# A change to a kernel

A Trainium2 kernel in raw Bass. Each change is traced through the code before it is run; then its result is given, and at the end why.

## The inputs

The reference program's inputs, by name, type and shape:

~~~text
x: float32 [8, 128, 512]
ctx_4096: float32 [8, 128, 512]
mask_Bx1x4096_ff1: float32 [8, 1, 512]
L0_xattn_Wq: float32 [64, 128]
L0_xattn_bq: float32 [64]
L0_xattn_Wk: float32 [64, 128]
L0_xattn_bk: float32 [64]
L0_xattn_Wv: float32 [64, 128]
L0_xattn_bv: float32 [64]
L0_xattn_Wo: float32 [128, 64]
L0_xattn_bo: float32 [128]
L0_ffn_gate_w: float32 [16, 512]
L0_ffn_bias: float32 [16]
L0_ffn_Wg: float32 [16, 256, 512]
L0_ffn_Wu: float32 [16, 256, 512]
L0_ffn_Wd: float32 [16, 512, 256]
L0_ffn_Sg: float32 [256, 512]
L0_ffn_Su: float32 [256, 512]
L0_ffn_Sd: float32 [512, 256]
L1_xattn_Wq: float32 [512, 512]
L1_xattn_bq: float32 [512]
L1_xattn_Wk: float32 [512, 512]
L1_xattn_bk: float32 [512]
L1_ffn_W: float32 [512, 512]
L1_ffn_bias: float32 [512]
L1_ffn_calib_min: float32 [512]
L1_ffn_calib_max: float32 [512]
L2_xattn_Wq: float32 [512, 512]
L2_xattn_Wk: float32 [512, 128]
L2_xattn_Wv: float32 [512, 128]
L2_xattn_Wo: float32 [512, 512]
L2_ffn_A: float32 [8, 16, 512]
L2_ffn_B: float32 [8, 512, 16]
L2_ffn_Wr: float32 [8, 512]
L2_ffn_br: float32 [8]
L3_ffn_gate_w: float32 [512, 8]
L3_ffn_up_w: float32 [512, 1024]
L3_ffn_down_w: float32 [1024, 512]
L3_ffn_fc1_w: float32 [512, 256]
L3_ffn_fc2_w: float32 [256, 512]
L3_ffn_expert_w: float32 [256, 256]
L3_ffn_ln_gamma: float32 [512]
L3_ffn_ln_beta: float32 [512]
~~~

## The kernel

This version passes the check below. Parts that the changes do not touch are left out, as marked.

~~~python
import concourse.bass as bass
from concourse import mybir
from contextlib import ExitStack
F32 = mybir.dt.float32
F32R = mybir.dt.float32r
BF16 = mybir.dt.bfloat16
ALU = mybir.AluOpType
ACT = mybir.ActivationFunctionType
AX = mybir.AxisListType
P = 128
B = 8
D = 512
NC = D // P
T = B * P
HALVES = 2
HB = B // HALVES
HT = HB * P
# ... lines 18 to 20 left out
class Core:
    def __init__(self, nc, ctx, dram):
# ... lines 23 to 29 left out
        self.rs = [ctx.enter_context(nc.sbuf_tensor(f"rstd_{i}", [P, B], F32)) for i in range(2)]
# ... lines 31 to 34 left out
    def sem(self, name):
        self.sems.append(self.nc.alloc_semaphore(name=name))
        return self.sems[-1]
# ... lines 38 to 44 left out
    def mean(self, b):
        return self.mv[1 - self.next][:, b, 0:1]
    def means(self):
        return self.mv[1 - self.next][:, :, 0]
    def rstd(self, b):
        return self.rs[1 - self.next][:, b:b + 1]
# ... lines 51 to 59 left out
class Norm:
    def __init__(self, core, scope, name, stat=None, mv=None, rs=None):
        self.core = core
# ... lines 63 to 81 left out
    def mean(self, b):
        return self.mv[:, b, 0:1]
    def rstd(self, b):
        return self.rs[:, b:b + 1]
# ... lines 86 to 88 left out
    def dve(self, dve, b):
        self.stats(dve, b, self.core.x[:, b, :])
# ... lines 91 to 94 left out
class NormTurned:
    def __init__(self, core, scope, name, hi, lo, bank=0, rows=2):
        self.core, self.hi, self.lo, self.first_bank, self.rows = core, hi, lo, bank, rows
        self.xn = sbuf(core.nc, scope, f"{name}_turn_xn", [P, rows, D])
        self.xn_ready = core.sem(f"{name}_xn_ready")
        self.turned = core.sem(f"{name}_turned")
        self.hi_ready = core.sem(f"{name}_turned_hi_ready")
        self.lo_ready = core.sem(f"{name}_turned_lo_ready")
# ... lines 103 to 106 left out
    def act(self, act, batches=range(B)):
        for b in batches:
            act.wait_ge(self.turned, b + 1)
            act.copy(self.tile(self.hi, b), self.bank(b)).then_inc(self.hi_ready, 1)
    def pe(self, pe, batches=range(B)):
        for b in batches:
            pe.wait_ge(self.xn_ready, b + 1)
            if b >= 2:
                pe.wait_ge(self.lo_ready, b - 1)
            for c in range(NC):
# ... lines 117 to 129 stand in the diff
                self.rest(dve, b)
    def rest(self, dve, b):
        dve.wait_ge(self.hi_ready, b + 1)
        dve.tensor_tensor(self.tile(self.lo, b), self.bank(b), self.tile(self.hi, b).bitcast(F32),
                          ALU.subtract).then_inc(self.lo_ready, 1)
class Weights:
    def __init__(self, core, name, pieces, stage=None):
        self.core, self.name, self.pieces = core, name, pieces
        self.raw, self.early = (core.raw, 2) if stage is None else (stage, 0)
        self.loaded = [core.sem(f"{name}_loaded_{i}") for i in range(2)]
        self.hi_ready = core.sem(f"{name}_w_hi_ready")
        self.lo_ready = core.sem(f"{name}_w_lo_ready")
    def load(self, sp):
        for i, (src, _, _) in enumerate(self.pieces):
            if i >= 2:
                sp.wait_ge(self.lo_ready, i - 1)
            if i >= self.early:
                sp.dma_start(self.raw[:, i % 2, 0:src.shape[1]], src).then_inc(self.loaded[i % 2], 16)
    def prefetch(self, sp, sources=None):
        sp.wait_ge(self.lo_ready, len(self.pieces))
        self.core.prefetch(sp, self.name, sources)
    def split_hi(self, act, pieces=None):
        for i in range(len(self.pieces)) if pieces is None else pieces:
            src, hi, _ = self.pieces[i]
            if i >= self.early:
                act.wait_ge(self.loaded[i % 2], 16 * ((i - self.early) // 2 + 1))
            act.copy(hi, self.raw[:, i % 2, 0:src.shape[1]]).then_inc(self.hi_ready, 1)
    def first_lo(self, dve):
        src, hi, lo = self.pieces[0]
        dve.wait_ge(self.hi_ready, 1)
        dve.tensor_tensor(lo, self.raw[:, 0, 0:src.shape[1]], hi.bitcast(F32),
                          ALU.subtract).then_inc(self.lo_ready, 1)
    def split_lo(self, pool, pieces=None):
        for i in range(len(self.pieces)) if pieces is None else pieces:
            src, hi, lo = self.pieces[i]
            if i == 1:
                pool.wait_ge(self.lo_ready, 1)
            pool.wait_ge(self.hi_ready, i + 1)
            if lo is None:
                if i:
                    pool.wait_ge(self.lo_ready, i)
                pool.sem_inc(self.lo_ready, 1)
            else:
                pool.tensor_tensor(lo, self.raw[:, i % 2, 0:src.shape[1]], hi.bitcast(F32),
                                   ALU.subtract).then_inc(self.lo_ready, 1)
    def subtract(self, dve, pieces):
        for i in pieces:
            src, hi, lo = self.pieces[i]
            dve.wait_ge(self.hi_ready, i + 1)
            dve.wait_ge(self.lo_ready, i)
            dve.tensor_tensor(lo, self.raw[:, i % 2, 0:src.shape[1]], hi.bitcast(F32),
                              ALU.subtract).then_inc(self.lo_ready, 1)
    def wait(self, pe, i):
        pe.wait_ge(self.lo_ready, i + 1)
# ... lines 184 to 199 left out
def l0_attention(core):
    nc, dram, ps = core.nc, core.dram, core.psum
    scale = float(A0_DH) ** -0.5
    with ExitStack() as lay:
# ... lines 204 to 216 left out
        with ExitStack() as part:
# ... lines 218 to 220 left out
            xn = sbuf(nc, part, "a0_xn", [P, 2, D])
# ... lines 222 to 235 left out
            xn_ready = core.sem("a0_xn_ready")
# ... lines 237 to 280 left out
            with nc.Block(no_gpsimd_drain=True) as block:
# ... lines 282 to 305 left out
                def _(pool):
# ... lines 307 to 324 left out
                    for b in range(B):
# ... lines 326 to 332 left out
                        for g in range(A0_GROUPS):
# ... lines 334 to 337 left out
                            pool.tensor_tensor(k[:, u % 2, :], kf[:, u % 2, :],
                                               k_hi[:, u % 2, :].bitcast(F32),
                                               ALU.subtract).then_inc(k_ready, 1)
                    ahead.pool(pool)
                @block.scalar
                def _(act):
                    act.wait_ge(first_loaded, 16)
                    act.copy(cols[:, :], first_cols).then_inc(cols_ready, 1)
# ... lines 346 to 367 left out
                    def take_out(u):
# ... lines 369 to 371 left out
                        act.copy(osb[:, u % 2, :], ps[:, V_BANK, :]).then_inc(o_ready, 1)
# ... lines 373 to 395 left out
                def _(dve):
                    def normalise(b):
                        dve.wait_ge(first.rstd_ready, b + 1)
                        if b >= 2:
                            dve.wait_ge(proj_done, A0_GROUPS * (b - 1))
                        dve.tensor_scalar(xn[:, b % 2, :], core.x[:, b, :], core.mean(b),
                                          core.rstd(b), ALU.subtract, ALU.mult).then_inc(xn_ready, 1)
                    def stack(u):
# ... lines 404 to 418 left out
                        dve.scalar_tensor_tensor(out=q[:, u % 2, :], in0=ps[:, Q_BANK, :],
                                                 scalar=cols[:, C_BQ + g:C_BQ + g + 1],
                                                 in1=q_lo[:, :].bitcast(F32), op0=ALU.add,
                                                 op1=ALU.subtract).then_inc(q_ready, 1)
# ... lines 423 to 461 left out
                    normalise(0)
# ... lines 463 to 469 left out
                    normalise(1)
# ... lines 471 to 476 left out
                    for u in range(UNITS + 1):
# ... lines 478 to 486 left out
                        if u % 2 == 0 and u // 2 + 2 < B:
                            normalise(u // 2 + 2)
# ... lines 489 to 505 left out
                def _(pe):
                    def project(u):
                        b, g = divmod(u, A0_GROUPS)
                        pe.wait_ge(xn_ready, b + 1)
# ... lines 510 to 638 left out
    core.next = 1 - core.next
    norm = Ahead(core, scope, f"{name}_second")
    core.next = 1 - core.next
    return norm
def l0_ffn(core):
    nc, dram, ps = core.nc, core.dram, core.psum
    with ExitStack() as lay:
        hi = sbuf(nc, lay, "f0_xn_hi", [P, NC, T], F32R)
        lo = sbuf(nc, lay, "f0_xn_lo", [P, NC, T], F32R)
        turned = NormTurned(core, lay, "f0", hi, lo, bank=4, rows=B)
# ... lines 649 to 660 left out
        before = sbuf(nc, lay, "f0_before", [P, 2 * P], BF16)
# ... lines 662 to 729 left out
        gate_hi_ready, gate_lo_ready = core.sem("f0_gate_hi_ready"), core.sem("f0_gate_lo_ready")
# ... lines 731 to 786 left out
        a_xn_ready, a_turned, a_xt_ready = (core.sem(f"a1_{n}") for n in ("xn_ready", "turned", "xt_ready"))
# ... lines 788 to 793 left out
        XT_BANK, JOB_BANK, S_BANK, ET_BANK, A_BANK = 0, 2, 4, 5, 6
        def a_keys(half, m):
            return turned.xn[:, (B - 1 if half == 0 else HB - 1) - m, :]
        with nc.Block(no_gpsimd_drain=True) as block:
            @block.sync
            def _(sp):
# ... lines 800 to 803 left out
                for b in range(B):
                    sp.wait_ge(turned.xn_ready, b + 1)
                    sp.dma_start(dram["f0_xn_rows"][b * P:(b + 1) * P, :], turned.xn[:, b, :])\
                      .then_inc(rows_stored, 16)
                sp.dma_start(dram["f0_xn_rows"][T:T + P, :], turned.xn[:, 0, :]).then_inc(rows_stored, 16)
# ... lines 809 to 875 left out
            def _(act):
                def job(j):
# ... lines 878 to 883 left out
                    if j == 0:
                        act.copy(flat_dn(dn_hi), dn).then_inc(dn_hi_ready, 1)
                    act.wait_ge(z_ready, j + 1)
                    act.copy(z_hi[:, ic, cols], z[:, j % 2, :]).then_inc(z_hi_ready, 1)
# ... lines 888 to 906 left out
                def tile_y(t):
# ... lines 908 to 910 left out
                    act.copy(t_y[:, t % F0_BUFS, :], ps[:, TY_BANK + t % 2, :]).then_inc(t_y_ready, 1)
                def take_joined(c):
                    act.wait_ge(a_joined_done, c + 1)
                    act.copy(a_joined[:, c, :], ps[:, c, :]).then_inc(a_joined_ready, 1)
                def take_keys(n):
# ... lines 916 to 918 left out
                    if m == NC:
                        ins = act.activation(a_row[:, half * HT:(half + 1) * HT], ps[0:1, bank, :], ACT.Identity,
                                             bias=a_vec[0:1, 2 * NC:], scale=1.0)
                    else:
# ... lines 923 to 925 left out
                        ins = act.activation(a_keys(half, m), ps[:, bank, :], ACT.Identity,
                                             bias=a_vec[:, NC + m:NC + m + 1], scale=a_scale)
                    ins.then_inc(a_keys_ready, 1)
# ... lines 929 to 940 left out
                def take_turned(b):
# ... lines 942 to 944 left out
                    act.copy(a_et[:, b % 2, :], ps[:, ET_BANK, 0:P]).then_inc(a_et_ready, 1)
                turned.act(act, range(0, 2))
                act.copy(flat(gu_hi), gu).then_inc(gu_hi_ready, 1)
                act.wait_ge(loaded, 64)
                act.copy(gate_hi[:, :, :], gate[:, :, :]).then_inc(gate_hi_ready, 1)
                turned.act(act, range(2, B))
                for h in range(HALVES):
                    act.wait_ge(logits_done, h + 1)
                    act.copy(logit[:, h * HT:(h + 1) * HT], ps[0:F0_E, LOGITS - h, :]).then_inc(logit_ready, 1)
# ... lines 954 to 987 left out
            def _(pool):
# ... lines 989 to 991 left out
                pool.tensor_tensor(flat(gu_lo), gu, flat(gu_hi).bitcast(F32), ALU.subtract).then_inc(gu_lo_ready, 1)
                for j in range(F0_JOBS):
                    ic, cols = job_place(j)
                    pool.wait_ge(z_hi_ready, j + 1)
                    pool.tensor_tensor(z_lo[:, ic, cols], z[:, j % 2, :], z_hi[:, ic, cols].bitcast(F32),
                                       ALU.subtract).then_inc(z_lo_ready, 1)
                    if j == 0:
                        pool.wait_ge(dn_hi_ready, 1)
                        pool.tensor_tensor(flat_dn(dn_lo), dn, flat_dn(dn_hi).bitcast(F32),
                                           ALU.subtract).then_inc(dn_lo_ready, 1)
# ... lines 1002 to 1033 left out
            def _(dve):
# ... lines 1035 to 1050 left out
                def choose():
# ... lines 1052 to 1054 left out
                    for b in range(B):
                        ins = dve.max(top[:, b, :], score[:, b, :])
                    after(ins)
                    for b in range(B):
                        ins = dve.max_index(top_at[:, b, :], top[:, b, :], score[:, b, :])
# ... lines 1060 to 1111 left out
                def send(b):
# ... lines 1113 to 1119 left out
                    for k in range(F0_TOPK):
                        ins = dve.tensor_scalar(sent[:, b * F0_TOPK + k, 1, :], at_tile[:, b * F0_TOPK + k, :],
                                                float(b * F0_TOPK + k - F0_PICKS), None, ALU.mult)
                    ins.then_inc(sent_ready, 1)
# ... lines 1124 to 1136 left out
                def tile_gu_lo(t):
                    i = dve.value_load(buffer[0:1, t:t + 1], min_val=0, max_val=F0_BUFS - 1)
                    dve.wait_ge(t_gu_hi_ready, t + 1)
                    dve.tensor_tensor(t_gu_lo[t % 2], t_gu[:, bass.ds(i, 1), :, :].rearrange("p i c n -> p (i c n)"),
                                      t_gu_hi[t % 2].bitcast(F32), ALU.subtract).then_inc(t_gu_lo_ready, 1)
                def tile_x_lo(t):
                    dve.wait_ge(t_x_hi_ready, t + 1)
                    dve.tensor_tensor(t_x_lo[:, t % 2, :, :],
                                      ps[:, X_BANK + t % 2, :].rearrange("p (c s) -> p c s", c=NC),
                                      t_x_hi[:, t % 2, :, :].bitcast(F32), ALU.subtract).then_inc(t_x_lo_ready, 1)
# ... lines 1147 to 1165 left out
                def rows(b):
# ... lines 1167 to 1171 left out
                    dve.tensor_scalar(a_xn[:, b % A_XN, :], core.x[:, b, :], ahead.mean(b), ahead.rstd(b),
                                      ALU.subtract, ALU.mult).then_inc(a_xn_ready, 1)
# ... lines 1174 to 1283 left out
            def _(pe):
# ... lines 1285 to 1380 left out
                def join(c, d):
                    if d == 0:
                        pe.wait_ge(a_w_loaded[0], 16)
                        pe.wait_ge(a_w_loaded[1], 16)
                        pe.wait_ge(z_ready, F0_JOBS if c >= 2 else F0_JOBS - 1)
                    mm = pe.matmul(ps[:, c, :], a_wk[:, d, c * P:(c + 1) * P], a_wq[:, d, :],
                                   start=d == 0, stop=d == NC - 1)
                    if d == NC - 1:
                        mm.then_inc(a_joined_done, 1)
# ... lines 1390 to 1485 left out
        core.next = 1 - core.next
def chunked(w):
    return w.rearrange("p c n -> p (c n)")
# ... lines 1489 to 1513 left out
def l1_ffn_l2_project(core, scratch, q_st, k_st, v):
    nc, dram, ps = core.nc, core.dram, core.psum
    xn, xr, wide, row_scale, wt, xq, xt = scratch
    with ExitStack() as part:
# ... lines 1518 to 1543 left out
        pieces = [(dram["a2_wkv"], w_hi[:, 0:A2_RAW], w_lo[:, 0:A2_RAW]),
# ... lines 1545 to 1553 left out
        weights = Weights(core, "a2", pieces, stage)
# ... lines 1555 to 1573 left out
        xn_ready, turned = core.sem("a2_xn_ready"), core.sem("a2_turned")
        hi_ready, lo_ready = core.sem("a2_hi_ready"), core.sem("a2_lo_ready")
# ... lines 1576 to 1587 left out
        with nc.Block(no_gpsimd_drain=True) as block:
# ... lines 1589 to 1637 left out
            def _(act):
# ... lines 1639 to 1647 left out
                def take_x(b):
# ... lines 1649 to 1651 left out
                    act.copy(xt[:, b % 2, :, :], turned_x()).then_inc(xt_ready, 1)
# ... lines 1653 to 1657 left out
                def turned_hi(b):
# ... lines 1659 to 1663 left out
                    act.copy(columns(hi, b), turned_bank(b)).then_inc(hi_ready, 1)
                def part_of(n):
# ... lines 1666 to 1668 left out
                    act.copy(part_hi[:, n % 2, :], ps[:, PROJ_BANK + n % 2, :]).then_inc(part_hi_ready, 1)
# ... lines 1670 to 1675 left out
                def query_stacks(n):
                    for i in (0, 2):
                        act.wait_ge(stack_done, 4 * n + i + 1)
                        act.copy(stack_tile(n, i), ps[:, STACK_BANK, :]).then_inc(even_ready, 1)
# ... lines 1680 to 1687 left out
                for c in range(NC):
                    act.wait_ge(w_turned, c + 1)
                    act.copy(wt[:, c, :].rearrange("p (m n) -> p m n", m=NC), turned_w(c)).then_inc(wt_ready, 1)
# ... lines 1691 to 1694 left out
                act.copy(row_scale[:, :], ps[:, Y_BANK, :]).then_inc(rs_ready, 1)
# ... lines 1696 to 1734 left out
            def _(dve):
# ... lines 1736 to 1741 left out
                def spread_scales():
                    dve.wait_ge(wide_ones, 1)
                    for m in range(NC):
                        ins = dve.tensor_scalar(wide[:, m, :], wide[:, m, :], rs[:, m:m + 1], None, ALU.mult)
                    ins.then_inc(wide_ready, 1)
                def clip(b):
# ... lines 1748 to 1751 left out
                    dve.tensor_tensor(xn[:, b, :], xn[:, b, :], high, ALU.min).then_inc(clipped, 1)
                def bounds(b):
                    dve.wait_ge(clipped, b + 1)
                    dve.tensor_reduce(mn[:, b:b + 1], xn[:, b, :], AX.X, ALU.min)
                    ins = dve.tensor_reduce(mxm[:, b:b + 1], xn[:, b, :], AX.X, ALU.max)
# ... lines 1757 to 1784 left out
                def normalise(b):
                    dve.wait_ge(ahead.rstd_ready, b + 1)
                    if b >= 2:
                        dve.wait_ge(turned, b - 1)
                    dve.tensor_scalar(turn_xn[:, b % 2, :], core.x[:, b, :], ahead.mean(b), ahead.rstd(b),
                                      ALU.subtract, ALU.mult).then_inc(xn_ready, 1)
                def turned_lo(b):
                    dve.wait_ge(hi_ready, b + 1)
                    dve.tensor_tensor(columns(lo, b), turned_bank(b), columns(hi, b).bitcast(F32),
                                      ALU.subtract).then_inc(lo_ready, 1)
                def part_of(n):
                    dve.wait_ge(part_hi_ready, n + 1)
                    dve.tensor_tensor(part_lo[:, n % 2, :], ps[:, PROJ_BANK + n % 2, :],
                                      part_hi[:, n % 2, :].bitcast(F32), ALU.subtract).then_inc(part_lo_ready, 1)
# ... lines 1799 to 1843 left out
            def _(pe):
# ... lines 1845 to 1862 left out
                def turn(b):
                    pe.wait_ge(xn_ready, b + 1)
                    if b < 2:
                        pe.wait_ge(v_ready, b + 1)
                    else:
                        pe.wait_ge(lo_ready, b - 1)
# ... lines 1869 to 1872 left out
                def project(n):
# ... lines 1874 to 1878 left out
                    else:
                        weights.wait(pe, WQB)
                        pe.wait_ge(lo_ready, HB * (half + 1))
# ... lines 1882 to 1952 left out
def l2_attend(core, q_st, k_st, v):
    nc, dram, ps = core.nc, core.dram, core.psum
    scale = float(A2_DH) ** -0.5
    with ExitStack() as part:
# ... lines 1957 to 1966 left out
        pieces = [(wo[0], chunked(wo_hi[:, 0:2, :]), chunked(wo_lo[:, 0:2, :])),
                  (wo[1], chunked(wo_hi[:, 2:, :]), chunked(wo_lo[:, 2:, :]))]
        weights = Weights(core, "a2o", pieces)
# ... lines 1970 to 1987 left out
        with nc.Block(no_gpsimd_drain=True) as block:
# ... lines 1989 to 1997 left out
            def _(act):
                def take_out(u):
# ... lines 2000 to 2002 left out
                    act.copy(osb[:, u % 2, :], ps[:, O_BANK + u % 2, :]).then_inc(o_ready, 1)
# ... lines 2004 to 2166 left out
def l2_ffn_l3_attention(core):
    nc, dram, ps = core.nc, core.dram, core.psum
    with ExitStack() as lay:
        hi = sbuf(nc, lay, "f2_xn_hi", [P, NC, T], F32R)
        lo = sbuf(nc, lay, "f2_xn_lo", [P, NC, T], F32R)
        turned = NormTurned(core, lay, "f2", hi, lo)
# ... lines 2173 to 2185 left out
        weights = Weights(core, "f2", [(dram["f2_a"], chunked(a_hi[:, :, :]), chunked(a_lo[:, :, :])),
                                       (dram["f2_b"], b_hi[:, :], b_lo[:, :])])
# ... lines 2188 to 2197 left out
        LOW_BANK, G_BANK, WEIGHT_BANK, LOW_Y_BANK = 2, 4, 6, 0
# ... lines 2199 to 2206 left out
        xn = sbuf(nc, lay, "a3_xn", [P, 2, D])
# ... lines 2208 to 2212 left out
        rstd = sbuf(nc, lay, "a3_scaled_rstd", [P, B])
# ... lines 2214 to 2217 left out
        xn_ready, q_hi_ready, q_lo_ready = (core.sem(f"a3_{n}") for n in ("xn_ready", "q_hi_ready", "q_lo_ready"))
# ... lines 2219 to 2233 left out
        with nc.Block(no_gpsimd_drain=True) as block:
            @block.sync
            def _(sp):
                sp.dma_start(br[:, :], dram["f2_br"]).then_inc(br_loaded, 16)
                sp.wait_ge(weights.lo_ready, len(weights.pieces))
                for h in range(HALVES):
                    sp.dma_start(core.raw[:, h, :], dram["ctx_rows"][h]).then_inc(ctx_loaded[h], 16)
                for h in range(HALVES):
                    sp.dma_start(chunked(v[h][:, :, :]), dram["ctx_turned"][h]).then_inc(v_loaded[h], 16)
# ... lines 2243 to 2245 left out
            def _(pool):
                def middle_scale(b):
                    middle.scale(pool, b)
                    pool.wait_ge(middle.rstd_ready, b + 1)
                    pool.tensor_tensor(rstd[:, b:b + 1], middle.rstd(b), scales[:, :], ALU.mult)\
                        .then_inc(rstd_scaled, 1)
                def query_lo(b):
# ... lines 2253 to 2255 left out
                    pool.tensor_tensor(q_lo[:, b % 2, :], xn[:, b % 2, :], q_hi[:, b % 2, :].bitcast(F32),
                                       ALU.subtract).then_inc(q_lo_ready, 1)
# ... lines 2258 to 2272 left out
            def _(act):
                def take_low(h):
                    act.wait_ge(low_done, h + 1)
                    act.copy(low[:, rows_of(h)], ps[:, LOW_BANK + h, :]).then_inc(low_ready, 1)
                def take_logit(h):
                    act.wait_ge(logits_done, h + 1)
                    act.activation(logit[:, rows_of(h)], ps[0:F2_H, G_BANK + h, :], ACT.Identity,
                                   bias=br[:, 0:1], scale=1.0).then_inc(logit_ready, 1)
                def query_hi(b):
                    act.wait_ge(xn_ready, b + 1)
                    if b >= 2:
                        act.wait_ge(scores_done, NC * (b - 1))
                    act.copy(q_hi[:, b % 2, :], xn[:, b % 2, :]).then_inc(q_hi_ready, 1)
                def ctx_hi(h):
                    act.wait_ge(ctx_loaded[h], 16)
                    act.copy(chunked(c_hi[:, h * HB:(h + 1) * HB, :]), core.raw[:, h, :]).then_inc(ctx_hi_ready, 1)
# ... lines 2289 to 2295 left out
                def take_turned(j):
# ... lines 2297 to 2299 left out
                    act.copy(columns(et, j), turned_bank(j)).then_inc(et_ready, 1)
                weights.split_hi(act, [0])
                turned.act(act, range(0, HB))
                weights.split_hi(act, [1])
# ... lines 2304 to 2313 left out
                for h in range(HALVES):
                    act.wait_ge(lt_ready, h + 1)
                    act.copy(lt_hi[:, rows_of(h)], lt[:, rows_of(h)]).then_inc(lt_hi_ready, 1)
# ... lines 2317 to 2325 left out
            def _(dve):
# ... lines 2327 to 2340 left out
                def query(b):
# ... lines 2342 to 2344 left out
                    dve.tensor_scalar(xn[:, b % 2, :], core.x[:, b, :], middle.mean(b), rstd[:, b:b + 1],
                                      ALU.subtract, ALU.mult).then_inc(xn_ready, 1)
                def first_query_lo():
                    dve.wait_ge(q_hi_ready, 1)
                    dve.tensor_tensor(q_lo[:, 0, :], xn[:, 0, :], q_hi[:, 0, :].bitcast(F32), ALU.subtract)\
                       .then_inc(q_lo_ready, 1)
                def ctx_lo(u):
# ... lines 2352 to 2354 left out
                    dve.tensor_tensor(chunked(c_lo[:, batches, :]),
                                      core.raw[:, h, part * PER_UNIT * D:(part + 1) * PER_UNIT * D],
                                      chunked(c_hi[:, batches, :]).bitcast(F32), ALU.subtract).then_inc(ctx_lo_ready, 1)
                def times_low(h):
                    dve.wait_ge(low_ready, h + 1)
                    dve.wait_ge(wide_turned, h + 1)
                    dve.tensor_tensor(lt[:, rows_of(h)], low[:, rows_of(h)], ps[:, G_BANK + h, :],
                                      ALU.mult).then_inc(lt_ready, 1)
                def low_rest(h):
                    dve.wait_ge(lt_hi_ready, h + 1)
                    dve.tensor_tensor(lt_lo[:, rows_of(h)], lt[:, rows_of(h)], lt_hi[:, rows_of(h)].bitcast(F32),
                                      ALU.subtract).then_inc(lt_lo_ready, 1)
# ... lines 2367 to 2386 left out
                weights.subtract(dve, [1])
# ... lines 2388 to 2391 left out
                dve.tensor_tensor(weight[:, :, :], by_row(), by_batch(col), ALU.subtract)\
# ... lines 2393 to 2432 left out
            def _(pe):
                def product(out, cols, h, chunks=range(NC)):
                    for c in chunks:
# ... lines 2436 to 2438 left out
                def logits(h):
                    pe.wait_ge(turned.lo_ready, HB * (h + 1))
                    product(ps[0:F2_H, G_BANK + h, :], slice(F2_HR, F2_N), h).then_inc(logits_done, 1)
                def lower(h, chunks=range(NC)):
                    mm = product(ps[:, LOW_BANK + h, :], slice(0, F2_HR), h, chunks)
                    if NC - 1 in chunks:
# ... lines 2445 to 2471 left out
                def attend(b, chunks):
# ... lines 2473 to 2478 left out
                    for m in chunks:
                        mm = pe.matmul(ps[:, Y_BANK + b % 2, :], v[h][:, m, i * P:(i + 1) * P],
                                       et[:, b % 2, m, :], start=m == 0, stop=m == NC - 1)
                    if NC - 1 in chunks:
# ... lines 2483 to 2497 left out
                for h in range(HALVES):
                    pe.wait_ge(wide_ready, h + 1)
                    for i in range(HB):
                        mm = pe.transpose(ps[:, G_BANK + h, i * P:(i + 1) * P],
# ... lines 2502 to 2520 left out
        core.next = 1 - core.next
F3_INT, F3_LAT, F3_E = 1024, 256, 8
F3_IC, F3_LC = F3_INT // P, F3_LAT // P
F3_FIRST = F3_LC * (D + F3_LAT) + NC * F3_E
def l3_ffn(core):
    nc, dram, ps = core.nc, core.dram, core.psum
    with ExitStack() as lay:
        hi = sbuf(nc, lay, "f3_xn_hi", [P, NC, T], F32R)
        lo = sbuf(nc, lay, "f3_xn_lo", [P, NC, T], F32R)
        turned = NormTurned(core, lay, "f3", hi, lo)
        def pair(name, shape):
            return (sbuf(nc, lay, f"f3_{name}_hi", shape, F32R), sbuf(nc, lay, f"f3_{name}_lo", shape, F32R))
        UP_N = 2 * P
        up, down = pair("up", [P, F3_INT // UP_N, NC * UP_N]), pair("down", [P, F3_IC, D])
        joined, fc2 = pair("joined", [P, NC, F3_LAT]), pair("fc2", [P, F3_LC, D])
        gate = pair("gate", [P, NC, F3_E])
        routed = pair("routed", [P, HALVES * F3_LC, HT])
# ... lines 2538 to 2540 left out
        fc1_turned = core.raw[:, 0, 0:F3_LC * D].rearrange("p (c h) -> p c h", c=F3_LC)
        expert = core.raw[:, 0, F3_LC * D:F3_LC * (D + F3_LAT)].rearrange("p (c m) -> p c m", c=F3_LC)
        gate_raw = core.raw[:, 0, F3_LC * (D + F3_LAT):F3_FIRST].rearrange("p (c e) -> p c e", c=NC)
        gamma, beta = core.raw[:, 0, RAW // 2:RAW // 2 + D], core.raw[:, 1, RAW // 2:RAW // 2 + D]
        side = core.raw[:, 0, RAW - D:]
        both = turned.xn
        top = sbuf(nc, lay, "f3_top", [P, B, F3_E])
        rw = sbuf(nc, lay, "f3_rw", [P, B])
        logit = turned.xn[0:F3_E, :, :].rearrange("p i n -> p (i n)")
        norm = Norm(core, lay, "f3o")
        def piece(name, parts, a, b):
            n = parts[0].shape[2]
            return (dram[name][:, a * n:b * n], chunked(parts[0][:, a:b, :]), chunked(parts[1][:, a:b, :]))
        pieces = [(dram["f3_first"], chunked(joined[0][:, :, :]), chunked(joined[1][:, :, :]))]
        pieces += [piece("f3_up", up, i, i + 1) for i in range(F3_INT // UP_N)]
        pieces += [piece("f3_fc2", fc2, 0, F3_LC)]
        pieces += [piece("f3_down", down, c, c + 2) for c in range(0, F3_IC, 2)]
        JOINED, UP, FC2 = 0, 1, 1 + F3_INT // UP_N
        LAST_UP, LAST = FC2 - 1, len(pieces) - 1
        weights = Weights(core, "f3", pieces)
# ... lines 2561 to 2567 stand in the diff
        def is_late(n):
            return jobs[n][1:] == ("up", F3_IC - 1)
# ... lines 2570 to 2576 stand in the diff
        job_done = core.sem("f3_job_done")
        hi_ready, lo_ready = core.sem("f3_hi_ready"), core.sem("f3_lo_ready")
        relu_ready, square_ready = core.sem("f3_relu_ready"), core.sem("f3_square_ready")
        h_hi_ready, h_lo_ready, late_lo_ready = (core.sem(f"f3_{n}") for n in
                                                 ("h_hi_ready", "h_lo_ready", "late_lo_ready"))
        side_done, side_ready = core.sem("f3_side_done"), core.sem("f3_side_ready")
        main_done, both_ready = core.sem("f3_main_done"), core.sem("f3_both_ready")
        gain_ready, shifted = core.sem("f3_gain_ready"), core.sem("f3_shifted")
        x_ready, stored = core.sem("f3_x_ready"), core.sem("f3_stored")
        SIDE_BANK, JOB_BANK, G_BANK, MAIN_BANK = 0, 2, 4, 6
        with nc.Block() as block:
            @block.sync
            def _(sp):
                weights.load(sp)
                sp.wait_ge(weights.lo_ready, len(pieces) - 1)
                sp.dma_start(gamma, dram["f3_gamma"]).then_inc(cols_loaded, 16)
                sp.dma_start(beta, dram["f3_beta"]).then_inc(cols_loaded, 16)
                for b in range(B):
                    sp.wait_ge(x_ready, b + 1)
                    sp.dma_start(dram["out"][b], core.x[:, b, :]).then_inc(stored, 16)
# ... lines 2597 to 2603 stand in the diff
                    pool.wait_ge(h_hi_ready, i + 1)
                    pool.tensor_tensor(h[1][:, jobs[n][2], :], square[:, i % 2, :],
                                       h[0][:, jobs[n][2], :].bitcast(F32), ALU.subtract).then_inc(h_lo_ready, 1)
                for half in range(HALVES):
                    for n in range(half * PER_HALF, (half + 1) * PER_HALF):
                        if n in SPLIT_AT:
                            weights.split_lo(pool, [FC2 + n - SPLIT_AT[0]])
                        if jobs[n][1] == "up" and not is_late(n):
                            square_lo(n)
                    if half == 0:
                        pool.wait_ge(cols_loaded, 32)
                        for b in range(B):
                            pool.wait_ge(turned.xn_ready, b + 1)
# ... lines 2617 to 2621 left out
            def _(act):
                def evacuate(n):
                    half, kind, m = jobs[n]
                    if kind == "joined":
                        act.wait_ge(job_done, n + 1)
                        act.copy(routed[0][:, half * F3_LC + m, :], ps[:, JOB_BANK + n % 2, :]).then_inc(hi_ready, 1)
# ... lines 2628 to 2634 left out
                        act.wait_ge(relu_ready, i + 1)
                        if half:
                            act.wait_ge(main_done, HB)
                        act.activation(h[0][:, m, :], relu[:, i % 2, :], ACT.Square).then_inc(h_hi_ready, 1)
                def take_side(b):
                    act.wait_ge(side_done, b + 1)
                    act.wait_ge(rw_ready, 1)
                    if b >= 1:
# ... lines 2643 to 2663 stand in the diff
                            for i in range(HALVES):
                                act.wait_ge(logits_done, i + 1)
                                act.copy(logit[:, i * HT:(i + 1) * HT], ps[0:F3_E, G_BANK + i, :])\
                                   .then_inc(logit_ready, 1)
                        n += 1
                    for b in range(half * HB, (half + 1) * HB):
                        take_side(b)
            @block.vector
            def _(dve):
                def evacuate(n):
                    half, kind, m = jobs[n]
                    if kind == "joined":
                        dve.wait_ge(hi_ready, before(n, "joined") + 1)
                        dve.tensor_tensor(routed[1][:, half * F3_LC + m, :], ps[:, JOB_BANK + n % 2, :],
                                          routed[0][:, half * F3_LC + m, :].bitcast(F32), ALU.subtract)\
                           .then_inc(lo_ready, 1)
                    else:
                        i = before(n, "up")
                        dve.wait_ge(relu_ready, i + 1)
                        if i >= 2:
                            dve.wait_ge(h_lo_ready, on_pool(n - 1 if jobs[n - 1][1] == "up" else n - F3_LC - 1))
                        dve.tensor_tensor(square[:, i % 2, :], relu[:, i % 2, :], relu[:, i % 2, :], ALU.mult)\
                           .then_inc(square_ready, 1)
                        if is_late(n):
                            dve.wait_ge(square_ready, i + 1)
                            dve.wait_ge(h_hi_ready, i + 1)
                            dve.tensor_tensor(h[1][:, m, :], square[:, i % 2, :], h[0][:, m, :].bitcast(F32),
                                              ALU.subtract).then_inc(late_lo_ready, 1)
                def add_side(b):
# ... lines 2693 to 2699 left out
                    dve.scalar_tensor_tensor(out=both[:, b % 2, :], in0=both[:, b % 2, :], scalar=norm.mean(b),
                                             in1=gamma, op0=ALU.subtract, op1=ALU.mult).then_inc(gain_ready, 1)
# ... lines 2702 to 2704 left out
                    dve.scalar_tensor_tensor(out=core.x[:, b, :], in0=both[:, b % 2, :], scalar=norm.rstd(b),
                                             in1=core.x[:, b, :], op0=ALU.mult, op1=ALU.add).then_inc(x_ready, 1)
                def routing():
                    dve.wait_ge(logits_turned, 1)
                    for b in range(B):
                        ins = dve.max(top[:, b, :], ps[:, G_BANK, b * F3_E:(b + 1) * F3_E])
                    ins.then_inc(top_ready, 1)
                    dve.wait_ge(top_ready, 1)
                    dve.tensor_tensor(rw[:, :], top[:, :, 0], top[:, :, 1], ALU.add).then_inc(rw_ready, 1)
                turned.dve(dve, range(0, 2))
# ... lines 2715 to 2732 stand in the diff
                        dve.wait_ge(cols_loaded, 32)
                    for b in range(half * HB, (half + 1) * HB):
# ... lines 2735 to 2747 stand in the diff
                        if jobs[n - 2][1] == "joined":
                            pe.wait_ge(lo_ready, before(n - 2, "joined") + 1)
                        else:
                            pe.wait_ge(relu_ready, before(n - 2, "up") + 1)
                    rows = slice(half * HT, (half + 1) * HT)
                    for c in range(NC):
                        if kind == "up":
                            stat = [u[:, m * P // UP_N, c * UP_N + m * P % UP_N:][:, 0:P] for u in up]
                        else:
                            stat = [part[:, c, m * P:(m + 1) * P] for part in joined]
# ... lines 2758 to 2760 left out
                def side_product(b):
                    half, i = divmod(b, HB)
                    pe.wait_ge(lo_ready, F3_LC * (half + 1))
# ... lines 2764 to 2766 left out
                    for c in range(F3_LC):
                        mm = matmul_split(pe, ps[:, SIDE_BANK + b % 2, :], routed[0][:, half * F3_LC + c, rows],
                                          routed[1][:, half * F3_LC + c, rows], fc2[0][:, c, :], fc2[1][:, c, :],
                                          c == 0, c == F3_LC - 1)
# ... lines 2771 to 2789 left out
                def logits():
                    pe.wait_ge(gate_lo_ready, 1)
                    for half in range(HALVES):
                        rows = slice(half * HT, (half + 1) * HT)
                        for c in range(NC):
                            mm = matmul_split(pe, ps[0:F3_E, G_BANK + half, :], gate[0][:, c, :], gate[1][:, c, :],
                                              hi[:, c, rows], lo[:, c, rows], c == 0, c == NC - 1)
                        mm.then_inc(logits_done, 1)
                def turn_logits():
                    pe.wait_ge(logit_ready, HALVES)
                    for b in range(B):
                        mm = pe.transpose(ps[:, G_BANK, b * F3_E:(b + 1) * F3_E],
# ... lines 2802 to 2817 stand in the diff
                for n in range(PER_HALF, PER_HALF + F3_LC):
                    product(n)
                turn_logits()
                weights.wait(pe, LAST)
                outputs(0)
                for n in range(PER_HALF + F3_LC, 2 * PER_HALF):
                    product(n)
                outputs(1)
def more_layouts(a, out, np):
# ... lines 2827 to 2890 left out
        core = Core(nc, ctx, dram)
# ... lines 2892 to 2944 left out
~~~

## The check

Each version is built for the chip and then run in the instruction-level simulator with its race detector on. The run must end, and the outputs must be finite and agree with the reference within bounds. A version can fail by a data race, a semaphore race, a deadlock, NaN or inf, wrong values, a read of memory that it has not written, or a refusal by the build. The simulator fills memory that was never written with NaN and refuses most reads of bytes that still belong to an earlier tile.

## Change 1, to the kernel above

~~~diff
--- before.py
+++ after.py
@@ -117,13 +117,14 @@
                 mm = pe.transpose(self.core.psum[:, self.first_bank + b % 2, c * P:(c + 1) * P],
                                   self.xn[:, b % self.rows, c * P:(c + 1) * P], self.core.ident[:, :])
             mm.then_inc(self.turned, 1)
+    def normalise(self, dve, b):
+        if b >= self.rows:
+            dve.wait_ge(self.turned, b - self.rows + 1)
+        dve.tensor_scalar(self.xn[:, b % self.rows, :], self.core.x[:, b, :], self.core.mean(b),
+                          self.core.rstd(b), ALU.subtract, ALU.mult).then_inc(self.xn_ready, 1)
     def dve(self, dve, batches=range(B)):
         for b in batches:
-            if b >= self.rows:
-                dve.wait_ge(self.turned, b - self.rows + 1)
-            dve.tensor_scalar(self.xn[:, b % self.rows, :], self.core.x[:, b, :], self.core.mean(b),
-                              self.core.rstd(b), ALU.subtract, ALU.mult)\
-               .then_inc(self.xn_ready, 1)
+            self.normalise(dve, b)
             if b >= 1:
                 self.rest(dve, b - 1)
             if b == B - 1:
@@ -2561,7 +2562,7 @@
         order = [("joined", m) for m in range(F3_LC)] + [("up", m) for m in range(F3_IC)]
         jobs = [(half, kind, m) for half in range(HALVES) for kind, m in order]
         PER_HALF = len(order)
-        SPLIT_AT = range(F3_LC, F3_LC + len(pieces) - FC2)
+        SPLIT_AT = range(F3_LC + 3, F3_LC + 3 + len(pieces) - FC2)
         UNTIL = (PER_HALF + F3_LC, 2 * PER_HALF)
         def before(n, kind):
             return sum(k == kind for _, k, _ in jobs[:n])
@@ -2570,7 +2571,7 @@
         def on_pool(n):
             return sum(k == "up" and m < F3_IC - 1 for _, k, m in jobs[:n])
         cols_loaded = core.sem("f3_cols_loaded")
-        product_done = core.sem("f3_product_done")
+        product_done, joined_hi_ready = core.sem("f3_product_done"), core.sem("f3_joined_hi_ready")
         gate_hi_ready, gate_lo_ready = core.sem("f3_gate_hi_ready"), core.sem("f3_gate_lo_ready")
         logits_done, top_ready, rw_ready = (core.sem(f"f3_{n}") for n in ("logits_done", "top_ready", "rw_ready"))
         logit_ready, logits_turned = core.sem("f3_logit_ready"), core.sem("f3_logits_turned")
@@ -2597,7 +2598,7 @@
                 sp.wait_ge(stored, 16 * B)
             @block.gpsimd
             def _(pool):
-                weights.split_lo(pool, range(UP, LAST_UP + 1))
+                pool.wait_ge(weights.lo_ready, FC2)
                 def square_lo(n):
                     i = before(n, "up")
                     pool.wait_ge(square_ready, i + 1)
@@ -2643,21 +2644,23 @@
                         act.wait_ge(both_ready, b)
                     act.mul(side, ps[:, SIDE_BANK + b % 2, :], rw[:, b:b + 1]).then_inc(side_ready, 1)
                 act.copy(gate[0][:, :, :], gate_raw).then_inc(gate_hi_ready, 1)
-                turned.act(act, range(0, 2))
-                act.wait_ge(product_done, 1)
-                act.copy(chunked(joined[0][:, :, :]),
-                         ps[:, G_BANK:G_BANK + 2, :].rearrange("p k n -> p (k n)")).then_inc(weights.hi_ready, 1)
-                turned.act(act, range(2, HB))
+                turned.act(act, range(0, HB))
+                for i in range(2):
+                    act.wait_ge(product_done, i + 1)
+                    act.copy(chunked(joined[0][:, 2 * i:2 * i + 2, :]), ps[:, G_BANK + i, :])\
+                       .then_inc(joined_hi_ready, 1)
+                act.wait_ge(joined_hi_ready, 2)
+                act.sem_inc(weights.hi_ready, 1)
+                turned.act(act, [HB])
                 weights.split_hi(act, [UP])
                 n = 0
                 for half in range(HALVES):
                     while n < UNTIL[half]:
                         evacuate(n)
-                        if n == F3_LC - 1:
-                            for b in range(HB, B):
-                                turned.act(act, [b])
-                                if UP + b - HB + 1 <= LAST_UP:
-                                    weights.split_hi(act, [UP + b - HB + 1])
+                        if UP + n + 1 <= LAST_UP:
+                            weights.split_hi(act, [UP + n + 1])
+                        if F3_LC <= n < F3_LC + HB - 1:
+                            turned.act(act, [HB + 1 + n - F3_LC])
                         if n in SPLIT_AT:
                             weights.split_hi(act, [FC2 + n - SPLIT_AT[0]])
                         if n == PER_HALF - 3:
@@ -2715,18 +2718,25 @@
                 dve.wait_ge(gate_hi_ready, 1)
                 dve.tensor_tensor(gate[1][:, :, :], gate_raw, gate[0][:, :, :].bitcast(F32),
                                   ALU.subtract).then_inc(gate_lo_ready, 1)
-                dve.wait_ge(gate_lo_ready, 1)
-                dve.wait_ge(weights.hi_ready, 1)
-                dve.tensor_tensor(chunked(joined[1][:, :, :]),
-                                  ps[:, G_BANK:G_BANK + 2, :].rearrange("p k n -> p (k n)"),
-                                  chunked(joined[0][:, :, :]).bitcast(F32), ALU.subtract).then_inc(weights.lo_ready, 1)
                 turned.dve(dve, range(2, HB + 1))
+                for i in range(2):
+                    dve.wait_ge(joined_hi_ready, i + 1)
+                    ins = dve.tensor_tensor(chunked(joined[1][:, 2 * i:2 * i + 2, :]), ps[:, G_BANK + i, :],
+                                            chunked(joined[0][:, 2 * i:2 * i + 2, :]).bitcast(F32), ALU.subtract)
+                ins.then_inc(weights.lo_ready, 1)
+                turned.normalise(dve, HB + 1)
+                turned.rest(dve, HB)
+                weights.subtract(dve, [UP])
                 n = 0
                 for half in range(HALVES):
                     while n < UNTIL[half]:
                         evacuate(n)
-                        if n == F3_LC - 1:
-                            turned.dve(dve, range(HB + 1, B))
+                        if UP + n + 1 <= LAST_UP:
+                            weights.subtract(dve, [UP + n + 1])
+                        if F3_LC <= n < F3_LC + HB - 1:
+                            if n < F3_LC + HB - 2:
+                                turned.normalise(dve, HB + 2 + n - F3_LC)
+                            turned.rest(dve, HB + 1 + n - F3_LC)
                         n += 1
                     if half == 0:
                         routing()
@@ -2735,13 +2745,14 @@
                         add_side(b)
             @block.tensor
             def _(pe):
-                def join():
-                    for m in range(NC):
+                def join(chunks):
+                    for m in chunks:
                         for c in range(F3_LC):
                             mm = pe.matmul(ps[:, G_BANK + m // 2, m % 2 * F3_LAT:(m % 2 + 1) * F3_LAT],
                                            fc1_turned[:, c, m * P:(m + 1) * P], expert[:, c, :],
                                            start=c == 0, stop=c == F3_LC - 1)
-                    mm.then_inc(product_done, 1)
+                    if chunks[-1] % 2:
+                        mm.then_inc(product_done, 1)
                 def product(n):
                     half, kind, m = jobs[n]
                     if n >= 2:
@@ -2802,16 +2813,21 @@
                                           logit[:, b * P:(b + 1) * P], core.ident[0:F3_E, 0:F3_E])
                     mm.then_inc(logits_turned, 1)
                 turned.pe(pe, range(0, 2))
-                join()
-                turned.pe(pe, range(2, HB))
+                join([0, 1])
+                turned.pe(pe, [2])
+                join([2])
+                turned.pe(pe, [3])
+                join([3])
+                turned.pe(pe, [HB])
                 weights.wait(pe, JOINED)
                 pe.wait_ge(turned.lo_ready, HB)
                 for n in range(F3_LC):
                     product(n)
-                turned.pe(pe, range(HB, B))
                 for n in range(F3_LC, PER_HALF):
                     weights.wait(pe, UP + jobs[n][2] * P // UP_N)
                     product(n)
+                    if n < F3_LC + HB - 1:
+                        turned.pe(pe, [HB + 1 + n - F3_LC])
                     if n == F3_LC:
                         pe.wait_ge(turned.lo_ready, B)
                         logits()
~~~

### Trace

1. The diff, hunk by hunk.
 - NormTurned: `normalise` is taken out of `dve`. It keeps the wait on `turned`, the write of `xn` and the increment of `xn_ready`.
 - `SPLIT_AT` moves by 3.
 - New semaphore `joined_hi_ready`.
 - Pool: `split_lo` over the UP pieces becomes `pool.wait_ge(weights.lo_ready, FC2)`.
 - ACT: joined-hi goes in two halves (banks 4 and 5), then a `sem_inc` of `weights.hi_ready`. Turned batches and UP splits are interleaved with `evacuate`.
 - DVE: joined-lo goes in two halves. A wait on `gate_lo_ready` and one on `weights.hi_ready` go. `subtract` of the UP pieces and the `normalise`/`rest` calls are interleaved.
 - PE: `join(chunks)` signals after odd chunks. It is interleaved with turned batches 2 and 3, and batch 4 comes before the products.
 - PE: batches 5 to 7 move into the up loop, one per trip.

2. Constants. F3_INT is 1024, so F3_IC = 8. F3_LAT is 256, so F3_LC = 2. PER_HALF = 10, HB = 4, B = 8. UP_N = 256 gives four up pieces, so UP = 1, FC2 = 5, LAST_UP = 4. The pieces number 1 + 4 + 1 + 4 = 10. `SPLIT_AT` is range(5, 10), five values for pieces 5 to 9, so the count agrees.

3. Does `join` signal the right number of times? `join([0, 1])` ends in 1, which is odd, and signals. `join([2])` does not; `join([3])` does. `product_done` reaches 2, and ACT waits for 1 and 2. Chunks 0 and 1 go to bank 4, chunks 2 and 3 to bank 5. ACT reads bank 4 only after the first signal, while PE may be writing bank 5. DVE reads bank 4 after `joined_hi_ready` 1, while ACT reads bank 5. Turned tiles use banks 0 and 1, as `bank=0` is the default. No bank is shared at one time here: the signal sits on the last matmul of each bank, and MATMULs complete in order as the Trainium skill's TensorE page has it.

4. Can `weights.hi_ready` rise early through `sem_inc`? `act.wait_ge(joined_hi_ready, 2)` stands before it, and both copies raise that semaphore on completion. After it, the value is 1, then `split_hi(act, [UP])` makes it 2. DVE's `subtract([1])` waits for 2 and for `lo_ready` 1. The removed DVE wait on `weights.hi_ready` is replaced by `joined_hi_ready`.

5. The removed `dve.wait_ge(gate_lo_ready, 1)`: can piece 2's load into raw slot 0 overtake the gate subtract, which reads `gate_raw` there? The load waits for `weights.lo_ready` 1, which the second joined subtract raises. On DVE that comes after the gate subtract and after six further tensor ops. The VectorE queue is strict FIFO, and its DRAIN holds back the next op until the pipe is empty. No overtaking shows in the printed lines.

6. The start of the turned chain on all engines.
 - DVE runs normalise 0, normalise 1, rest 0, the gate subtract, then `turned.dve(2..4)`: normalise 2, rest 1, normalise 3, rest 2, normalise 4, rest 3.
 - PE for b = 2, 3, 4 waits for `lo_ready` 1, 2, 3, which rest 0, 1, 2 give.
 - ACT takes 0 to 3, then the joined halves, then batch 4.
 - DVE does joined-lo, normalise 5, then rest 4, which needs `hi_ready` 5 from ACT's batch 4. PE has turned batch 4 after `join([3])`.

 All of these can be met. `turned.lo_ready` is 5 after rest 4.

7. Jobs 0 and 1. PE waits for `weights.wait(pe, JOINED)` (1) and `turned.lo_ready` 4, then issues products 0 and 1. ACT evacuates 0 and splits piece 2, evacuates 1 and splits piece 3. DVE does `subtract([2])` and `subtract([3])` after its own evacuations. The pool waits for `weights.lo_ready` 5. Each has its producer ahead of it.

8. The first trip of the up loop on PE, n = 2. `weights.wait(pe, UP + 0)` needs 2, given by `subtract([1])`. `product(2)` is issued. Next `if n < F3_LC + HB - 1` is 2 < 5, so `turned.pe(pe, [HB + 1 + n - F3_LC])` is batch 5. It needs `xn_ready` 6 (normalise 5) and `lo_ready` 4 (rest 3), both met. `turned.turned` becomes 6. Then, in the same trip, the unchanged context runs: `if n == F3_LC: pe.wait_ge(turned.lo_ready, B)`, that is, 8.

9. Can `turned.lo_ready` reach 8 while PE stands there? Its only printed increment is in `rest`, once per batch. `rest(7)` waits for `hi_ready` 8, and ACT's `act` for b = 7 waits for `turned` 8. PE raises `turned` for batches 6 and 7 only in trips n = 3 and n = 4, which come behind this wait on its own queue.
 - ACT: job 2, `split_hi` of piece 4, `turned.act([5])`, so `hi_ready` is 6. Next is job 3, whose product PE has not issued.
 - DVE: evacuates job 2, `subtract([4])`, normalise 6, `rest(5)`, so `lo_ready` is 6. Then `evacuate(3)` waits for `relu_ready` 2.
 
 Even if DVE and ACT ran on freely, `rest(6)` would need `turned` 7. The value stops at 6, below 8. Before the change, `turned.pe(pe, range(HB, B))` stood in front of the loop, so all eight batches were on the queue before this wait.

10. Could a left-out line supply the rest? The lines around the loop and the class's `pe`, `rest` and `act` are printed; no other printed line touches `turned.lo_ready`. `weights.lo_ready` and the f3 `lo_ready` are other semaphores. TensorE may pull only weight loads ahead, so batches 6 and 7 cannot pass the wait.

11. Remaining places, briefly. The pool's later `split_lo(FC2 + ...)` comes after its own wait for 5, so it cannot run before the UP subtracts. `logits()` overwriting banks 4 and 5 comes after the stuck wait and is not reached.

12. Forecast. One fault is certain on every schedule: PE waits at n = 2 for a count of 8 that needs PE's own transposes from n = 3 and n = 4. ACT and DVE then stall behind job 3, so the kernel should stop in a deadlock. The other new accesses that were checked are ordered.

Verdict before the run: it deadlocks (chance of passing: 2 in 100).

### Result

The version deadlocked.

~~~text
DeadlockException: Deadlock detected!
simulate(): machine quiescent with 11 timeline(s) still parked — deadlock:
  Core 0: DVE waits for ACT, ACT waits for PE, PE waits for DVE.
  Core 0: DVE is stuck at I-14969 (TensorTensor, kernel.py:2688): f3_relu_ready (Sem125) is 1 and must be >= 2. ACT I-14784 (Activation, kernel.py:2634) would add 1, but ACT is stuck at it; 14 more instructions would add to it.
  Core 0: ACT is stuck at I-14784 (Activation, kernel.py:2634): f3_job_done (Sem122) is 3 and must be >= 4. PE I-15267 (Matmult, kernel.py:188) would add 1, but comes 37 instructions after I-15229, where PE is stuck; 16 more instructions would add to it.
  Core 0: PE is stuck at I-15229 (EventSemaphore, just before kernel.py:186): f3_turned_lo_ready (Sem103) is 6 and must be >= 8. DVE I-14973 (TensorTensor, kernel.py:134) would add 1, but comes 2 instructions after I-14969, where DVE is stuck; 1 more instruction would add to it.
  Core 0: SP is stuck at I-14618 (DMACopy, kernel.py:1
~~~

## Trying a fix

Step 9 found this: PE's `f3_turned_lo_ready` stands at 6 of 8, ACT's `f3_job_done` at 3 of 4, DVE's `f3_relu_ready` at 1 of 2; SP's line is cut. The repair must put the wait behind batch 7's transposes at n = 4.

~~~diff
--- before.py
+++ after.py
@@ -2829,5 +2829,5 @@
                     if n < F3_LC + HB - 1:
                         turned.pe(pe, [HB + 1 + n - F3_LC])
-                    if n == F3_LC:
+                    if n == F3_LC + HB - 1:
                         pe.wait_ge(turned.lo_ready, B)
                         logits()
~~~

The wait now stands at n = 5. PE has by then issued batches 5 to 7 and jobs 2 to 5, so DVE can reach `rest(7)` after job 4 and raise the count to 8. ACT wants `logits_done` only at n = 7, after product 7, so no new cycle appears. The remaining risk is a hidden race, such as the dropped `gate_lo_ready` wait, or a left-out line; same-engine completion order makes that unlikely. Chance of passing: 88 in 100.

The patched version passed the check.

The run confirms that the wait at n = 5 ends the deadlock and that no second fault stops this version in the simulator; it was not run on a chip. The patch cures the fault, adds no wait, and keeps the change's spread of batches 5 to 7. It gives up an early `logits()`, which now follows `product(5)`. That is one trip later than the count needs: batch 7's transposes already stand before the same test at n = 4 (a wait there was not run). No run tested the dropped `gate_lo_ready` wait alone.

## Why change 1 failed

The rule follows from the code: a wait cannot be met by increments that depend on later instructions of its own queue. Before the change, `turned.pe(pe, range(HB, B))` stood in front of the loop and protected this wait. The TensorE page allows only LDWEIGHTS to be pulled ahead of MATMULs in flight, so a chip would hang too (not run).

The trace in hindsight. The forecast was right, by the reported cause. Steps 8 and 9 decided it.

Step 5 has two false statements. "after six further tensor ops" should be seven: normalise 2, rest 1, normalise 3, rest 2, normalise 4, rest 3 and the first joined subtract precede the one that raises `weights.lo_ready`. "DRAIN holds back the next op until the pipe is empty" is too general: the VectorE page says that a next op that is not held starts earlier.

Its question also rests on a wrong premise. Piece 2's load fills columns 0 to 1023 of raw slot 0 (`NC * UP_N` is 1024), while `gate_raw` begins at column `F3_LC * (D + F3_LAT)` = 1536, so that load does not touch what the gate subtract reads. The dropped `gate_lo_ready` wait is also absent from the patched version, which passed the check; its safety on a chip was not run.

Step 10 rested in part on unprinted lines; the message confirms it.

To carry over. When transposes are spread over the trips of a loop, check each wait left inside it for a full count: every producer on that same queue must be issued in an earlier position, followed through the engines between.
